# A change to a kernel

A Trainium2 kernel in raw Bass. Each change is traced through the code before it is run; then its result is given, and at the end why.

## The inputs

From the reference program:

~~~python
kernel_name = 'mk_adj_preln_d1_adj_r2_1b1718'
_drawn_inputs = setup_inputs
def setup_inputs(seed: int=0):
    np.random.seed(seed)
    _w = jnp.asarray
    def _rec_inputs():
        import jax
        import jax.numpy as jnp
        _gk = jax.random.key(seed)
        x = -0.0001538 + 1 * jax.random.normal(jax.random.fold_in(_gk, 1), (128, 128, 384), jnp.float32)
        _a = jax.random.bernoulli(jax.random.fold_in(_gk, 2), 0.125, (128, 128, 128))
        _a = jnp.logical_or(_a, jnp.swapaxes(_a, -1, -2))
        _a = jnp.logical_or(_a, jnp.eye(128, dtype=bool))
        adj = _a
        return (x, adj)
    x, adj = _rec_inputs()
    def _L0_gnn_setup():
        import jax, jax.numpy as jnp
        import numpy as np
        B, S, H = (4, 1024, 384)
        NUM_HEADS = 6
        HEAD_SIZE = H // NUM_HEADS
        NEG = -9000000000000000.0
        def _heads(x):
            b, s, _ = x.shape
            return x.reshape(b, s, NUM_HEADS, HEAD_SIZE).transpose(0, 2, 1, 3)
        key = jax.random.key(seed)
        ks = jax.random.split(key, 10)
        seq_inputs = jax.random.normal(ks[0], (B, S, H), dtype=jnp.float32)
        gm = jax.random.randint(ks[1], (B, S, S), 0, 2) > 0
        graph_mask = gm | jnp.eye(S, dtype=bool)[None]
        sc = 1.0 / np.sqrt(H)
        Wq = jax.random.normal(ks[2], (H, H), dtype=jnp.float32) * sc
        bq = jnp.zeros((H,), dtype=jnp.float32)
        Wk = jax.random.normal(ks[3], (H, H), dtype=jnp.float32) * sc
        bk = jnp.zeros((H,), dtype=jnp.float32)
        Wv = jax.random.normal(ks[4], (H, H), dtype=jnp.float32) * sc
        bv = jnp.zeros((H,), dtype=jnp.float32)
        Wf = jax.random.normal(ks[5], (H, H), dtype=jnp.float32) * sc
        bf = jnp.zeros((H,), dtype=jnp.float32)
        return {'seq_inputs': seq_inputs, 'Wq': Wq, 'bq': bq, 'Wk': Wk, 'bk': bk, 'Wv': Wv, 'bv': bv, 'Wf': Wf, 'bf': bf, 'graph_mask': graph_mask}
    _L0_gnn_all = _L0_gnn_setup()
    _L0_gnn_in = {k: v for k, v in _L0_gnn_all.items() if k in ('Wq', 'bq', 'Wk', 'bk', 'Wv', 'bv', 'Wf', 'bf')}
    del _L0_gnn_all
    return {'x': x, 'adj': adj, 'L0_gnn_Wq': _L0_gnn_in['Wq'], 'L0_gnn_bq': _L0_gnn_in['bq'], 'L0_gnn_Wk': _L0_gnn_in['Wk'], 'L0_gnn_bk': _L0_gnn_in['bk'], 'L0_gnn_Wv': _L0_gnn_in['Wv'], 'L0_gnn_bv': _L0_gnn_in['bv'], 'L0_gnn_Wf': _L0_gnn_in['Wf'], 'L0_gnn_bf': _L0_gnn_in['bf']}
def setup_inputs(seed=0):
    import zlib
    import numpy as np
    out = dict(_drawn_inputs(seed))
    spreads = {'L0_gnn_bq': (0.0, 0.8),
     'L0_gnn_bk': (0.0, 0.8),
     'L0_gnn_bv': (0.0, 0.1),
     'L0_gnn_bf': (0.0, 0.1)}
    factors = {}
    for name, (base, spread) in spreads.items():
        noise = np.random.default_rng([zlib.crc32(name.encode()), seed]).standard_normal(out[name].shape)
        drawn = base * np.exp(spread * noise) if base else spread * noise
        out[name] = jnp.asarray(drawn.astype(out[name].dtype))
    for name, factor in factors.items():
        out[name] = (out[name] * factor).astype(out[name].dtype)
    return out
~~~

## The kernel

This version passes the check below. Lines that stand in the diff are not repeated here, as marked.

~~~python
from contextlib import ExitStack
import concourse.bass as bass
# ... lines 3 to 8 stand in the diff
AX = mybir.AxisListType
GRAPHS, NODES, FEAT = 128, 128, 384
HEADS, HEAD = 6, 64
PAIRS = HEADS // 2
KT = FEAT // 128
GROUP = 4
COLS = GROUP * NODES
TILES = 2 * PAIRS
RING = 2 * GROUP
NEG = -9000000000000000.0
# ... lines 19 to 25 stand in the diff
    with ctx:
        def sb(name, shape, dt=F32):
            return ctx.enter_context(nc.sbuf_tensor(name, shape, dt))
        def ps(name, shape):
            return ctx.enter_context(nc.psum_tensor(name, shape, F32))
        def sem(name):
            return ctx.enter_context(nc.semaphore(name))
        w_raw = {n: sb(f"w_raw_{n}", [128, KT, FEAT]) for n in "qkvf"}
        w_hi = {n: sb(f"w_hi_{n}", [128, KT, FEAT], F32R) for n in "qkvf"}
        w_lo = {n: sb(f"w_lo_{n}", [128, KT, FEAT], F32R) for n in "qkvf"}
        qk_bias = sb("qk_bias", [128, 2, PAIRS])
        bv_col = sb("bv_col", [128, KT])
# ... lines 38 to 43 stand in the diff
        x_in = sb("x_in", [128, RING, FEAT])
        x_bias = sb("x_bias", [128, RING, FEAT])
        adj_in = sb("adj_in", [128, 2, GROUP, NODES], U8)
        mask = sb("mask", [128, 2, NODES])
        stats = sb("stats", [128, 2, 6])
        moments = sb("moments", [128, 2, 2])
        rstd = sb("rstd", [128, 2, 2])
        shift = sb("shift", [128, 2, 2])
# ... lines 52 to 58 stand in the diff
        sums = sb("sums", [128, 2, HEADS])
        inv_sums = sb("inv_sums", [128, 2, HEADS])
        pt = sb("pt", [128, HEADS, NODES])
        ct_hi = sb("ct_hi", [128, PAIRS, NODES], F32R)
        ct_lo = sb("ct_lo", [128, PAIRS, NODES], F32R)
        y = sb("y", [128, 2, FEAT])
        ps_s = ps("ps_s", [128, 2, 512])
        ps_pt = ps("ps_pt", [128, 2, 512])
# ... lines 67 to 74 stand in the diff
        ob_ready = sem("ob_ready")
        x_loaded = [sem(f"x_loaded{r}") for r in range(RING)]
        adj_loaded = [sem(f"adj_loaded{p}") for p in range(2)]
        bn_done = sem("bn_done")
        moments_ready = sem("moments_ready")
        rstd_step = sem("rstd_step")
        norm_ready = sem("norm_ready")
        h_ready = sem("h_ready")
        ht_ps = sem("ht_ps")
# ... lines 84 to 89 stand in the diff
        mask_step = sem("mask_step")
        mask_ready = sem("mask_ready")
        scores_ps = sem("scores_ps")
        masked = sem("masked")
        max_ready = sem("max_ready")
        exp_done = sem("exp_done")
        inv_ready = sem("inv_ready")
        probs_ready = sem("probs_ready")
        pt_ps = sem("pt_ps")
        pt_ready = sem("pt_ready")
        ct_ps = sem("ct_ps")
        ct_hi_ready = sem("ct_hi_ready")
        ct_lo_ready = sem("ct_lo_ready")
        proj_ps = sem("proj_ps")
        xb_ready = sem("xb_ready")
        y_ready = sem("y_ready")
        stored = [sem(f"stored{i}") for i in range(2)]
        def valid(u):
            return not isinstance(u, int) or 0 <= u < GRAPHS
# ... lines 109 to 116 stand in the diff
                    slot(base + i, FIRST + i)
            for t in range(LOOP_END, GRAPHS + LATE):
                slot(t, t % RING)
        def turns(u, k, d):
            r = (k + d) % RING
            return 2 * (u - r) + 16
        def group_of(t, k):
            return (k % RING) // GROUP, k % GROUP
        def tiles_of(j):
            return ([0, 1], [2], [3, 4], [5])[j]
        x_rows = x.rearrange("g n f -> n g f")
        out_rows = out.rearrange("g n f -> n g f")
        adj_rows = adj.rearrange("g q k -> q g k")
# ... lines 130 to 143 stand in the diff
                    sp.dma_start(x_in[:, r, :], x_rows[:, bass.ds(u, 1), :].rearrange("n g f -> n (g f)")
                                 ).then_inc(x_loaded[r], 16)
                if k % GROUP == 1 and valid(t + 3):
                    if isinstance(t, int):
                        wait(sp, mask_ready, t - 1)
                    sp.dma_start(adj_in[:, ((k + 3) % RING) // GROUP, :, :], adj_rows[:, bass.ds(t + 3, GROUP), :]
                                 ).then_inc(adj_loaded[((k + 3) % RING) // GROUP], 16)
                if valid(t - LATE):
                    u, r = t - LATE, (k - LATE) % 2
                    wait(sp, y_ready, u + 1)
                    sp.dma_start(out_rows[:, bass.ds(u, 1), :].rearrange("n g f -> n (g f)"), y[:, r, :]
                                 ).then_inc(stored[r], 16)
            slots(sp, slot)
            for r in range(2):
                sp.wait_ge(stored[r], 16 * GRAPHS // 2)
        @block.tensor
        def _(pe):
            mm = nc.tensor.matmul
            def split_product(psum, parts_a, parts_b, inc):
                todo = [(a, b, i) for i in range(KT) for a, b in ((0, 0), (0, 1), (1, 0))]
# ... lines 164 to 176 stand in the diff
                    cols = slice(j * NODES, (j + 1) * NODES)
# ... lines 178 to 188 stand in the diff
                    wait(pe, pt_ready, t - 1)
                    for hd in range(HEADS):
                        bank, at = hd // PAIRS, hd % PAIRS
                        last = nc.tensor.transpose(ps_pt[:, bank, at * NODES:(at + 1) * NODES],
# ... lines 193 to 222 stand in the diff
                    wait(pe, pt_ready, t)
                    wait(pe, ht_lo_ready, min(t + 8, GRAPHS) if isinstance(t, int) else t + 8)
                    for pair in range(PAIRS):
                        for odd in range(2):
                            rows = slice(odd * HEAD, (odd + 1) * HEAD)
                            f = (2 * pair + odd) * HEAD
# ... lines 229 to 237 stand in the diff
                    wait(pe, ct_lo_ready, t)
                    if isinstance(t, int):
                        wait(pe, ht_lo_ready, u)
                    for i in range(KT):
                        last = nc.tensor.transpose(ps_t[:, i * 128:(i + 1) * 128],
                                                   h[:, (k + NORM) % 2, i * 128:(i + 1) * 128], ident[:, :])
                    last.then_inc(ht_ps, 1)
# ... lines 245 to 252 stand in the diff
            slots(pe, slot)
# ... lines 254 to 262 stand in the diff
                    wait(act, pt_ps, t)
                    wait(act, ct_ps, t - 1)
                    activation(pt[:, :, :].rearrange("p (b h) n -> p b (h n)", b=2), ps_pt[:, :, 0:PAIRS * NODES],
                               ACT.Copy).then_inc(pt_ready, 1)
                if valid(t + NORM):
                    u, r = t + NORM, (k + NORM) % RING
                    wait(act, norm_ready, u + 1)
                    wait(act, x_loaded[r], turns(u, k, NORM))
# ... lines 271 to 280 stand in the diff
                    activation(ct_hi[:, :, :].rearrange("p a n -> p (a n)"), ps_t[:, 0:FEAT],
                               ACT.Copy).then_inc(ct_hi_ready, 1)
                if valid(t):
                    b = k % 2
                    wait(act, max_ready, t + 1)
                    wait(act, inv_ready, t - 1)
                    for hd in range(HEADS):
# ... lines 288 to 293 stand in the diff
                    wait(act, ht_ps, u + 1)
                    if j == 0:
                        wait(act, qk_ps, 2 * (t + GROUP))
                        wait(act, v_ps, t + GROUP)
# ... lines 298 to 317 stand in the diff
                    u, r = t - LATE, (k - LATE) % RING
                    wait(dve, proj_ps, u + 1)
                    wait(dve, xb_ready, u + 1)
                    if not isinstance(t, int) or u >= 2:
                        wait(dve, stored[r % 2], 8 * (u - r % 2))
                    tt(y[:, r % 2, :], ps_r[:, 0:FEAT], x_bias[:, r, :], ALU.add).then_inc(y_ready, 1)
                if valid(t):
                    b = k % 2
                    wait(dve, scores_ps, t + 1)
                    wait(dve, mask_ready, t + 1)
                    wait(dve, pt_ps, t - 1)
# ... lines 329 to 335 stand in the diff
                    u, r = t + STATS, (k + STATS) % RING
                    wait(dve, x_loaded[r], turns(u, k, STATS))
                    nc.vector.bn_stats(stats[:, r % 2, :], x_in[:, r, :]).then_inc(bn_done, 1)
                    wait(dve, norm_ready, u - 1)
                    dve.wait_ge(bn_done, u + 1)
                if valid(t):
                    wait(dve, exp_done, t - 1)
                    dve.wait_ge(masked, 2 * t + 2)
                    nc.vector.tensor_reduce(neg_max[:, b, :], s[:, b, :, :], AX.X, ALU.max,
# ... lines 345 to 374 stand in the diff
                    at = slice(ju * NODES, (ju + 1) * NODES)
# ... lines 376 to 382 stand in the diff
            nc.gpsimd.memset(ones[:, :], 1.0).then_inc(pool_const, 1)
            nc.gpsimd.memset(minus_half[:, :], -0.5).then_inc(pool_const, 1)
            pool.wait_ge(pool_const, 3)
# ... lines 386 to 393 stand in the diff
                if valid(t + STATS):
                    wait(pool, moments_ready, t + STATS + 1)
                    wait(pool, h_ready, t + STATS - 1)
                if valid(t + 1):
                    pu, ju = group_of(t + 1, k + 1)
                    if ju == 0:
                        wait(pool, adj_loaded[pu], 2 * (t + 1 - pu * GROUP) + 16)
                    wait(pool, masked, 2 * t)
                if valid(t + XB):
                    r = (k + XB) % RING
                    nc.gpsimd.tensor_tensor(x_bias[:, r, :], x_in[:, r, :], out_bias[:, :], ALU.add
                                            ).then_inc(xb_ready, 1)
                if valid(t + STATS):
                    u, b = t + STATS, (k + STATS) % 2
                    nc.gpsimd.tensor_scalar(rstd[:, b, 0:1], moments[:, b, 1:2], EPS, None, ALU.add
                                            ).then_inc(rstd_step, 1)
                    nc.gpsimd.tensor_scalar(shift[:, b, 0:1], moments[:, b, 0:1], -1.0, None, ALU.mult
                                            ).then_inc(rstd_step, 1)
                if valid(t + 1):
                    nc.gpsimd.tensor_scalar(mask[:, (k + 1) % 2, :], adj_in[:, pu, ju, :], -NEG, NEG,
                                            ALU.mult, ALU.add).then_inc(mask_ready, 1)
                if valid(t + STATS):
                    pool.wait_ge(rstd_step, 3 * u + 2)
                    nc.gpsimd.tensor_tensor(rstd[:, b, 1:2], rstd[:, b, 0:1], minus_half[:, :], ALU.pow
                                            ).then_inc(rstd_step, 1)
                    pool.wait_ge(rstd_step, 3 * u + 3)
                    nc.gpsimd.tensor_tensor(shift[:, b, 1:2], shift[:, b, 0:1], rstd[:, b, 1:2], ALU.mult
                                            ).then_inc(norm_ready, 1)
                if valid(t):
                    b = k % 2
                    wait(pool, inv_ready, t + 1)
# ... lines 425 to 431 stand in the diff
    import concourse.bacc as _bacc
    from concourse import mybir as _mybir
    from concourse.bass_utils import run_bass_kernel_spmd as _run
    nc = _bacc.Bacc("TRN2", target_bir_lowering=False, num_devices=1)
    arrays, args = {}, []
    for name in _INS:
        a = _np.ascontiguousarray(inputs[name])
        arrays[f"in_{name}"] = a
        args.append(nc.dram_tensor(f"in_{name}", a.shape, _mybir.dt.from_np(a.dtype), kind="ExternalInput").ap())
    shape = inputs["x"].shape
    args.append(nc.dram_tensor("out_0", shape, _mybir.dt.float32, kind="ExternalOutput").ap())
    graph_attention(nc, *args)
    r = _run(nc, [arrays], core_ids=[0])
    return r.results[0]["out_0"]
~~~

## The check

Each version is built for the chip and then run in the instruction-level simulator with its race detector on. The run must end, and the outputs must be finite and agree with the reference within bounds. A version can fail by a data race, a semaphore race, a deadlock, NaN or inf, wrong values, a read of memory that it has not written, or a refusal by the build. The simulator fills memory that was never written with NaN and refuses most reads of bytes that still belong to an earlier tile. The race detector takes semaphore waits and drains, with what follows from them, as order. Queue order serves between TensorE's matmuls and transposes, except in the row-tile case below; on another engine it does not order a compute instruction's write after an earlier compute instruction's read, whatever the distance. It also counts as data races, when nothing orders them, two engines on one PSUM bank and 32-partition quadrant, reads included; two matmuls from different row tiles of one tiling mode into one bank and quadrant; and two Pool instructions in which different Q7 cores both read or both write the same 16 partitions, the cores being counted from each operand's start partition. A wait on an engine's compute instruction covers its earlier compute instructions. Most reads of SBUF or PSUM bytes last written under another tensor's name are refused, padding included.

## Change 1, to the kernel above

~~~diff
--- before.py
+++ after.py
@@ -3,6 +3,8 @@
 from concourse import mybir
 F32 = mybir.dt.float32
 F32R = mybir.dt.float32r
+F16 = mybir.dt.float16
+I32 = mybir.dt.int32
 U8 = mybir.dt.uint8
 ALU = mybir.AluOpType
 ACT = mybir.ActivationFunctionType
@@ -19,7 +21,10 @@
 EPS = 1e-5
 SCALE = 1.0 / HEAD ** 0.5
 LOAD, STATS, NORM, LATE = 12, 9, 8, 2
-XB = 6
+XB = 3
+EXPONENT = 0x7F800000
+TOP = 16.0
+TINY = 2.0 ** -100
 FIRST, LOOP_END = 4, 116
 def graph_attention(nc, x, adj, Wq, bq, Wk, bk, Wv, bv, Wf, bf, out):
     ctx = ExitStack()
@@ -38,6 +43,11 @@
         bv_wide = sb("bv_wide", [128, KT, 128])
         bf_row = sb("bf_row", [1, FEAT])
         out_bias = sb("out_bias", [128, FEAT])
+        largest = sb("largest", [128, 2, 3])
+        largest_all = sb("largest_all", [128, 2])
+        power = sb("power", [128, 2])
+        w_scale = sb("w_scale", [128, 2])
+        unscale = sb("unscale", [128, 3])
         ident = sb("ident", [128, 128])
         ones = sb("ones", [128, 128])
         minus_half = sb("minus_half", [128, 1])
@@ -52,7 +62,10 @@
         h = sb("h", [128, 2, FEAT])
         ht_hi = sb("ht_hi", [128, 2, KT, COLS], F32R)
         ht_lo = sb("ht_lo", [128, 2, KT, COLS], F32R)
-        qk = sb("qk", [128, 2, TILES, COLS])
+        q_st = sb("q_st", [128, 2, PAIRS, 2, COLS], F16)
+        k_hi = sb("k_hi", [128, 2, PAIRS, 2, COLS], F16)
+        k_lo = sb("k_lo", [128, 2, PAIRS, 2, COLS], F16)
+        q_low = sb("q_low", [128, COLS], F16)
         v = sb("v", [128, 2, GROUP, FEAT])
         s = sb("s", [128, 2, HEADS, NODES])
         neg_max = sb("neg_max", [128, 2, HEADS])
@@ -67,8 +80,13 @@
         ps_qk = [ps(f"ps_qk{i}", [128, COLS]) for i in range(2)]
         ps_t = ps("ps_t", [128, 512])
         ps_r = ps("ps_r", [128, 512])
-        w_loaded = sem("w_loaded")
-        w_split = sem("w_split")
+        w_loaded = {n: sem(f"w_loaded_{n}") for n in "qkvf"}
+        b_loaded = sem("b_loaded")
+        w_hi_ready = sem("w_hi_ready")
+        w_lo_ready = sem("w_lo_ready")
+        scale_step = sem("scale_step")
+        largest_ready = sem("largest_ready")
+        scale_ready = sem("scale_ready")
         pool_const = sem("pool_const")
         bv_ready = sem("bv_ready")
         ob_ps = sem("ob_ps")
@@ -84,6 +102,8 @@
         ht_hi_ready = sem("ht_hi_ready")
         ht_lo_ready = sem("ht_lo_ready")
         qk_ps = sem("qk_ps")
+        qk_hi_ready = sem("qk_hi_ready")
+        qk_out = sem("qk_out")
         qk_ready = sem("qk_ready")
         v_ps = sem("v_ps")
         v_ready = sem("v_ready")
@@ -109,8 +129,10 @@
         def wait(eng, semaphore, value):
             if not isinstance(value, int) or value > 0:
                 eng.wait_ge(semaphore, value)
-        def slots(eng, slot):
+        def slots(eng, slot, weights=lambda: None):
             for t in range(-LOAD, FIRST):
+                if t == -GROUP:
+                    weights()
                 slot(t, t % RING)
             with eng.Fori(FIRST, LOOP_END - RING + 1, RING) as base:
                 for i in range(RING):
@@ -130,14 +152,20 @@
         block = ctx.enter_context(nc.Block())
         @block.sync
         def _(sp):
-            for n, w in zip("qkvf", (Wq, Wk, Wv, Wf)):
-                sp.dma_start(w_raw[n][:, :, :], w.rearrange("(k p) n -> p k n", p=128)).then_inc(w_loaded, 16)
-            with nc.allow_non_contiguous_dma(reason="three bias vectors, once"):
-                for i, b in enumerate((bq, bk)):
-                    sp.dma_start(qk_bias[:, i, :], b.rearrange("(k p) -> p k", p=128)).then_inc(w_loaded, 16)
-                sp.dma_start(bv_col[:, :], bv.rearrange("(k p) -> p k", p=128)).then_inc(w_loaded, 16)
-            sp.dma_start(bf_row[:, :], bf.rearrange("(a n) -> a n", a=1)).then_inc(w_loaded, 16)
+            def weights():
+                loads = {"v": Wv, "q": Wq, "k": Wk, "f": Wf}
+                for n, w in loads.items():
+                    sp.dma_start(w_raw[n][:, :, :], w.rearrange("(k p) n -> p k n", p=128)).then_inc(w_loaded[n], 16)
+                    if n == "v":
+                        with nc.allow_non_contiguous_dma(reason="three bias vectors, once"):
+                            for i, b in enumerate((bq, bk)):
+                                sp.dma_start(qk_bias[:, i, :], b.rearrange("(k p) -> p k", p=128)
+                                             ).then_inc(b_loaded, 16)
+                            sp.dma_start(bv_col[:, :], bv.rearrange("(k p) -> p k", p=128)).then_inc(b_loaded, 16)
+                        sp.dma_start(bf_row[:, :], bf.rearrange("(a n) -> a n", a=1)).then_inc(b_loaded, 16)
             def slot(t, k):
+                if isinstance(t, int) and t == 3 - LOAD:
+                    weights()
                 if valid(t + LOAD):
                     u, r = t + LOAD, (k + LOAD) % RING
                     wait(sp, xb_ready, u - RING + 1)
@@ -164,13 +192,14 @@
                 for n, (a, b, i) in enumerate(todo):
                     last = mm(psum, parts_a[a](i), parts_b[b](i), start=n == 0, stop=n == len(todo) - 1)
                 last.then_inc(*inc)
-            pe.wait_ge(bv_ready, 1)
+            def output_bias():
+                pe.wait_ge(bv_ready, 1)
+                pe.wait_ge(w_loaded["f"], 16)
+                pe.wait_ge(b_loaded, 64)
+                for i in range(KT):
+                    mm(ps_s[:, 0, 0:FEAT], bv_wide[:, i, :], w_raw["f"][:, i, :], start=i == 0, stop=False)
+                mm(ps_s[:, 0, 0:FEAT], ones[0:1, :], bf_row[:, :], start=False, stop=True).then_inc(ob_ps, 1)
             pe.wait_ge(pool_const, 4)
-            for i in range(KT):
-                mm(ps_r[:, 0:FEAT], bv_wide[:, i, :], w_raw["f"][:, i, :], start=i == 0, stop=False)
-            mm(ps_r[:, 0:FEAT], ones[0:1, :], bf_row[:, :], start=False, stop=True).then_inc(ob_ps, 1)
-            pe.wait_ge(w_split, 8)
-            pe.wait_ge(ob_ready, 1)
             def slot(t, k):
                 p, j = group_of(t, k)
                 if valid(t):
@@ -178,11 +207,13 @@
                     if j == 0:
                         wait(pe, qk_ready, 2 * (t + GROUP))
                     wait(pe, masked, 2 * t)
+                    if isinstance(t, int) and t == 0:
+                        wait(pe, ob_ready, 1)
                     for pair in range(PAIRS):
                         for odd in range(2):
-                            rows = slice(odd * HEAD, (odd + 1) * HEAD)
-                            last = mm(ps_s[:, odd, pair * NODES:(pair + 1) * NODES], qk[rows, p, pair, cols],
-                                      qk[rows, p, PAIRS + pair, cols], start=True, stop=True)
+                            for part in (k_hi, k_lo):
+                                last = mm(ps_s[:, odd, pair * NODES:(pair + 1) * NODES], q_st[:, p, pair, odd, cols],
+                                          part[:, p, pair, odd, cols], start=part is k_hi, stop=part is k_lo)
                     last.then_inc(scores_ps, 1)
                 if valid(t - 1):
                     wait(pe, probs_ready, t)
@@ -193,30 +224,37 @@
                                                    s[:, (k - 1) % 2, hd, :], ident[:, :])
                     last.then_inc(pt_ps, 1)
                 g = t - j + GROUP
+                at_h = slice(j * NODES, (j + 1) * NODES)
+                tiles = tiles_of(j)
+                two = len(tiles) == 2
+                done = t + GROUP
                 def qk_tile(tile):
                     wn, pair = "qk"[tile // PAIRS], tile % PAIRS
                     at = slice(pair * 128, (pair + 1) * 128)
-                    n_slot = g - GROUP + j
-                    two = len(tiles_of(j)) == 2
-                    if two and tile == tiles_of(j)[1]:
-                        wait(pe, qk_ready, 2 * (n_slot + GROUP))
+                    if two and tile == tiles[0]:
+                        wait(pe, v_ready, done)
                     else:
-                        wait(pe, qk_ready, 2 * (n_slot + GROUP) - (1 if not two else 2))
+                        wait(pe, qk_out, 2 * done - (0 if two else 1))
                     split_product(ps_qk[tile % 2][:, :],
                                   [lambda i: w_hi[wn][:, i, at], lambda i: w_lo[wn][:, i, at]],
                                   [lambda i: ht_hi[:, 1 - p, i, :], lambda i: ht_lo[:, 1 - p, i, :]],
                                   (qk_ps, 1 if two else 2))
-                if valid(g):
-                    if j == 0:
-                        wait(pe, ht_hi_ready, g + GROUP)
-                        wait(pe, ht_lo_ready, g + GROUP)
+                def v_tile(psum):
+                    split_product(psum, [lambda i: ht_hi[:, 1 - p, i, at_h], lambda i: ht_lo[:, 1 - p, i, at_h]],
+                                  [lambda i: w_hi["v"][:, i, :], lambda i: w_lo["v"][:, i, :]], (v_ps, 1))
+                if valid(g) and j == 0:
+                    wait(pe, ht_hi_ready, g + GROUP)
+                    wait(pe, ht_lo_ready, g + GROUP)
+                if valid(g) and isinstance(t, int) and t == -GROUP:
+                    wait(pe, w_hi_ready, 1)
+                    wait(pe, w_lo_ready, 1)
+                if valid(g) and two:
                     wait(pe, y_ready, t - 1)
                     if isinstance(t, int):
-                        wait(pe, v_ready, t + GROUP)
-                    at = slice(j * NODES, (j + 1) * NODES)
-                    split_product(ps_r[:, 0:FEAT],
-                                  [lambda i: ht_hi[:, 1 - p, i, at], lambda i: ht_lo[:, 1 - p, i, at]],
-                                  [lambda i: w_hi["v"][:, i, :], lambda i: w_lo["v"][:, i, :]], (v_ps, 1))
+                        wait(pe, v_ready, done)
+                    v_tile(ps_r[:, 0:FEAT])
+                if valid(g) and not two:
+                    qk_tile(tiles[0])
                 if valid(t - 1):
                     pp, jj = group_of(t - 1, k - 1 + RING)
                     wait(pe, v_ready, t)
@@ -229,9 +267,20 @@
                             last = mm(ps_t[rows, pair * NODES:(pair + 1) * NODES], v[:, pp, jj, f:f + HEAD],
                                       pt[:, odd * PAIRS + pair, :], start=True, stop=True)
                     last.then_inc(ct_ps, 1)
-                if valid(g):
-                    for tile in tiles_of(j):
+                if valid(g) and isinstance(t, int) and t == -GROUP:
+                    wait(pe, w_hi_ready, 3)
+                    wait(pe, w_lo_ready, 3)
+                if valid(g) and two:
+                    for tile in tiles:
                         qk_tile(tile)
+                if valid(g) and not two:
+                    wait(pe, qk_out, 2 * done)
+                    v_tile(ps_qk[1 - tiles[0] % 2][:, 0:FEAT])
+                if isinstance(t, int) and t == -GROUP:
+                    output_bias()
+                if isinstance(t, int) and t == 0:
+                    wait(pe, w_hi_ready, 4)
+                    wait(pe, w_lo_ready, 4)
                 if valid(t + NORM):
                     u = t + NORM
                     wait(pe, h_ready, u + 1)
@@ -245,8 +294,9 @@
                 if valid(t - 1):
                     wait(pe, ct_hi_ready, t)
                     wait(pe, ct_lo_ready, t)
-                    wait(pe, v_ready, min(t + 5, GRAPHS) if isinstance(t, int) else t + 5)
-                    if isinstance(t, int):
+                    if two and valid(g):
+                        wait(pe, v_ready, t + GROUP + 1)
+                    else:
                         wait(pe, y_ready, t - 1)
                     split_product(ps_r[:, 0:FEAT], [lambda i: ct_hi[:, i, :], lambda i: ct_lo[:, i, :]],
                                   [lambda i: w_hi["f"][:, i, :], lambda i: w_lo["f"][:, i, :]], (proj_ps, 1))
@@ -254,9 +304,13 @@
         @block.scalar
         def _(act):
             activation = nc.scalar.activation
-            act.wait_ge(w_loaded, 16 * 8)
-            for n in "qkvf":
-                activation(w_hi[n][:, :, :], w_raw[n][:, :, :], ACT.Copy).then_inc(w_split, 1)
+            def weights():
+                for n in "vqkf":
+                    act.wait_ge(w_loaded[n], 16)
+                    if n in "qk":
+                        act.wait_ge(scale_ready, 1)
+                    scale = w_scale[:, "qk".index(n):"qk".index(n) + 1] if n in "qk" else 1.0
+                    activation(w_hi[n][:, :, :], w_raw[n][:, :, :], ACT.Copy, scale=scale).then_inc(w_hi_ready, 1)
             def slot(t, k):
                 p, j = group_of(t, k)
                 if valid(t - 1):
@@ -271,10 +325,25 @@
                     wait(act, ht_ps, u - 1)
                     activation(h[:, r % 2, :], x_in[:, r, :], ACT.Relu, bias=shift[:, r % 2, 1:2],
                                scale=rstd[:, r % 2, 1:2]).then_inc(h_ready, 1)
-                if valid(t + GROUP):
+                tiles = tiles_of(j)
+                two = len(tiles) == 2
+                def v_tile():
                     wait(act, v_ps, t + GROUP + 1)
                     wait(act, ct_ps, t - 3)
-                    activation(v[:, 1 - p, j, :], ps_r[:, 0:FEAT], ACT.Copy).then_inc(v_ready, 1)
+                    psum = ps_r if two else ps_qk[1 - tiles[0] % 2]
+                    activation(v[:, 1 - p, j, :], psum[:, 0:FEAT], ACT.Copy).then_inc(v_ready, 1)
+                def qk_tile(tile):
+                    which, pair = tile // PAIRS, tile % PAIRS
+                    count = 1 if two and tile == tiles[0] else 2
+                    wait(act, qk_ps, 2 * (t + GROUP) + count)
+                    if j == 0 and tile == 0:
+                        wait(act, scores_ps, t)
+                    activation((q_st, k_hi)[which][:, 1 - p, pair, 0, :], ps_qk[tile % 2][:, :], ACT.Identity,
+                               bias=qk_bias[:, which, pair:pair + 1]).then_inc(qk_hi_ready, 1 if two else 2)
+                if valid(t + GROUP) and two:
+                    v_tile()
+                if valid(t + GROUP) and not two:
+                    qk_tile(tiles[0])
                 if valid(t - 1):
                     wait(act, ct_ps, t)
                     wait(act, proj_ps, t - 1)
@@ -288,6 +357,11 @@
                         last = activation(s[:, b, hd, :], s[:, b, hd, :], ACT.Exp, bias=neg_max[:, b, hd:hd + 1],
                                           accum_out=sums[:, b, hd:hd + 1])
                     last.then_inc(exp_done, 1)
+                if valid(t + GROUP) and two:
+                    for tile in tiles:
+                        qk_tile(tile)
+                if valid(t + GROUP) and not two:
+                    v_tile()
                 if valid(t + NORM):
                     u = t + NORM
                     pu, ju = group_of(u, k + NORM)
@@ -298,20 +372,47 @@
                     activation(ht_hi[:, pu, :, ju * NODES:(ju + 1) * NODES],
                                ps_t[:, 0:FEAT].rearrange("p (k n) -> p k n", k=KT),
                                ACT.Copy).then_inc(ht_hi_ready, 1)
-            slots(act, slot)
+            slots(act, slot, weights)
         @block.vector
         def _(dve):
             tt = nc.vector.tensor_tensor
-            dve.wait_ge(w_loaded, 16 * 8)
-            nc.vector.tensor_copy(bv_wide[:, :, :], bv_col[:, :].unsqueeze(2).to_broadcast([128, KT, 128])
-                                  ).then_inc(bv_ready, 1)
-            for i, n in enumerate("qkvf"):
-                dve.wait_ge(w_split, i + 1)
-            for n in "qkvf":
-                dve.wait_ge(w_split, 4)
-                tt(w_lo[n][:, :, :], w_raw[n][:, :, :], w_hi[n][:, :, :].bitcast(F32), ALU.subtract).then_inc(w_split, 1)
-            dve.wait_ge(ob_ps, 1)
-            nc.vector.tensor_copy(out_bias[:, :], ps_r[:, 0:FEAT]).then_inc(ob_ready, 1)
+            scalar = nc.vector.tensor_scalar
+            copy = nc.vector.tensor_copy
+            def low_weights(names):
+                for n in names:
+                    dve.wait_ge(w_hi_ready, "vqkf".index(n) + 1)
+                    scale = w_scale[:, "qk".index(n):"qk".index(n) + 1] if n in "qk" else 1.0
+                    nc.vector.scalar_tensor_tensor(out=w_lo[n][:, :, :], in0=w_raw[n][:, :, :], scalar=scale,
+                                                   in1=w_hi[n][:, :, :].bitcast(F32), op0=ALU.mult, op1=ALU.subtract
+                                                   ).then_inc(w_lo_ready, 1)
+            def weights():
+                dve.wait_ge(b_loaded, 64)
+                copy(bv_wide[:, :, :], bv_col[:, :].unsqueeze(2).to_broadcast([128, KT, 128])).then_inc(bv_ready, 1)
+                for i, n in enumerate("qk"):
+                    dve.wait_ge(w_loaded[n], 16)
+                    nc.vector.tensor_reduce(largest[:, i, 0:1], w_raw[n][:, :, :], AX.XY, ALU.max,
+                                            apply_absolute_value=True).then_inc(scale_step, 1)
+                    nc.vector.tensor_reduce(largest[:, i, 1:2], qk_bias[:, i, :], AX.X, ALU.max,
+                                            apply_absolute_value=True).then_inc(scale_step, 1)
+                dve.wait_ge(scale_step, 4)
+                tt(largest[:, :, 2], largest[:, :, 0], largest[:, :, 1], ALU.max).then_inc(scale_step, 1)
+                low_weights("v")
+                dve.wait_ge(largest_ready, 1)
+                scalar(largest[:, :, 2], largest_all[:, :], TINY, None, ALU.max).then_inc(scale_step, 1)
+                dve.wait_ge(scale_step, 6)
+                scalar(power[:, :].bitcast(I32), largest[:, :, 2].bitcast(I32), EXPONENT, None, ALU.bitwise_and
+                       ).then_inc(scale_step, 1)
+                dve.wait_ge(scale_step, 7)
+                nc.vector.reciprocal(w_scale[:, :], power[:, :]).then_inc(scale_step, 1)
+                scalar(unscale[:, 0:2], power[:, :], 1.0 / TOP, None, ALU.mult).then_inc(scale_step, 1)
+                dve.wait_ge(scale_step, 9)
+                scalar(w_scale[:, :], w_scale[:, :], TOP, None, ALU.mult).then_inc(scale_step, 1)
+                scalar(unscale[:, 2:3], unscale[:, 0:1], unscale[:, 1:2], SCALE, ALU.mult, ALU.mult
+                       ).then_inc(scale_step, 1)
+                dve.wait_ge(scale_step, 11)
+                tt(qk_bias[:, :, :], qk_bias[:, :, :], w_scale[:, :].unsqueeze(2).to_broadcast([128, 2, PAIRS]),
+                   ALU.mult).then_inc(scale_ready, 1)
+                low_weights("qkf")
             def slot(t, k):
                 p, j = group_of(t, k)
                 if valid(t - LATE):
@@ -329,7 +430,8 @@
                     for odd in range(2):
                         nc.vector.scalar_tensor_tensor(
                             out=s[:, b, odd * PAIRS:(odd + 1) * PAIRS, :],
-                            in0=ps_s[:, odd, 0:PAIRS * NODES].rearrange("p (h n) -> p h n", h=PAIRS), scalar=SCALE,
+                            in0=ps_s[:, odd, 0:PAIRS * NODES].rearrange("p (h n) -> p h n", h=PAIRS),
+                            scalar=unscale[:, 2:3],
                             in1=mask[:, b:b + 1, :].to_broadcast([128, PAIRS, NODES]), op0=ALU.mult, op1=ALU.add,
                         ).then_inc(masked, 1)
                 if valid(t + STATS):
@@ -345,30 +447,54 @@
                                             negate=True).then_inc(max_ready, 1)
                 if valid(t + STATS):
                     nc.vector.bn_aggr(moments[:, r % 2, :], stats[:, r % 2, :]).then_inc(moments_ready, 1)
-                def qk_tile(tile):
+                tiles = tiles_of(j)
+                two = len(tiles) == 2
+                def count(tile):
+                    return 2 * (t + GROUP) + (1 if two and tile == tiles[0] else 2)
+                def qk_lower(tile):
                     which, pair = tile // PAIRS, tile % PAIRS
-                    two = len(tiles_of(j)) == 2
-                    n = 2 * (t + GROUP) + (1 if two and tile == tiles_of(j)[0] else 2)
-                    wait(dve, qk_ps, n)
-                    if j == 0 and tile == 0:
-                        wait(dve, scores_ps, t)
-                    nc.vector.tensor_scalar(qk[:, 1 - p, tile, :], ps_qk[tile % 2][:, :],
-                                            qk_bias[:, which, pair:pair + 1], None, ALU.add
-                                            ).then_inc(qk_ready, 1 if two else 2)
+                    wait(dve, qk_hi_ready, count(tile))
+                    upper = (q_st, k_hi)[which][:, 1 - p, pair, 0, :]
+                    lower = q_low[:, :] if which == 0 else k_lo[:, 1 - p, pair, 0, :]
+                    nc.vector.scalar_tensor_tensor(out=lower, in0=ps_qk[tile % 2][:, :],
+                                                   scalar=qk_bias[:, which, pair:pair + 1], in1=upper,
+                                                   op0=ALU.add, op1=ALU.subtract).then_inc(qk_out, 1 if two else 2)
+                def qk_stack(tile):
+                    which, pair = tile // PAIRS, tile % PAIRS
+                    top, bottom = slice(0, HEAD), slice(HEAD, 2 * HEAD)
+                    dve.wait_ge(qk_out, count(tile))
+                    if which == 0:
+                        q = q_st[:, 1 - p, pair, :, :]
+                        copy(q[bottom, 1, :], q[bottom, 0, :])
+                        copy(q[top, 1, :], q_low[bottom, :])
+                        last = copy(q[bottom, 0, :], q_low[top, :])
+                    else:
+                        for part in (k_hi, k_lo):
+                            kk = part[:, 1 - p, pair, :, :]
+                            copy(kk[bottom, 1, :], kk[bottom, 0, :])
+                            copy(kk[top, 1, :], kk[bottom, 0, :])
+                            last = copy(kk[bottom, 0, :], kk[top, 0, :])
+                    last.then_inc(qk_ready, 1 if two else 2)
+                if valid(t + GROUP) and not two:
+                    qk_lower(tiles[0])
                 if valid(t - 1):
                     wait(dve, ct_hi_ready, t)
                     tt(ct_lo[:, :, :].rearrange("p a n -> p (a n)"), ps_t[:, 0:FEAT],
                        ct_hi[:, :, :].rearrange("p a n -> p (a n)").bitcast(F32), ALU.subtract
                        ).then_inc(ct_lo_ready, 1)
-                if valid(t + GROUP):
-                    qk_tile(tiles_of(j)[0])
+                if valid(t + GROUP) and not two:
+                    qk_stack(tiles[0])
                 if valid(t):
                     wait(dve, exp_done, t + 1)
                     wait(dve, probs_ready, t - 1)
                     nc.vector.reciprocal(inv_sums[:, k % 2, :], sums[:, k % 2, :]).then_inc(inv_ready, 1)
-                if valid(t + GROUP):
-                    for tile in tiles_of(j)[1:]:
-                        qk_tile(tile)
+                if valid(t + GROUP) and two:
+                    for tile in tiles:
+                        qk_lower(tile)
+                        qk_stack(tile)
+                if isinstance(t, int) and t == -GROUP:
+                    dve.wait_ge(ob_ps, 1)
+                    copy(out_bias[:, :], ps_s[:, 0, 0:FEAT]).then_inc(ob_ready, 1)
                 if valid(t + NORM):
                     u = t + NORM
                     pu, ju = group_of(u, k + NORM)
@@ -376,7 +502,7 @@
                     wait(dve, ht_hi_ready, u + 1)
                     tt(ht_lo[:, pu, :, at], ps_t[:, 0:FEAT].rearrange("p (k n) -> p k n", k=KT),
                        ht_hi[:, pu, :, at].bitcast(F32), ALU.subtract).then_inc(ht_lo_ready, 1)
-            slots(dve, slot)
+            slots(dve, slot, weights)
         @block.gpsimd
         def _(pool):
             nc.gpsimd.memset(ident[:, :], 0.0).then_inc(pool_const, 1)
@@ -386,8 +512,14 @@
             nc.gpsimd.affine_select(out=ident[:, :], in_=ident[:, :], compare_op=ALU.not_equal, fill=1.0, base=0,
                                     pattern=[[-1, 128]], channel_multiplier=1).then_inc(pool_const, 1)
             pool.wait_ge(pool_const, 4)
-            pool.wait_ge(ob_ready, 1)
+            RMAX = bass.bass_isa.ReduceOp.max
+            def weights():
+                pool.wait_ge(scale_step, 5)
+                nc.gpsimd.partition_all_reduce(largest_all[:, :], largest[:, :, 2], 128, RMAX
+                                               ).then_inc(largest_ready, 1)
             def slot(t, k):
+                if isinstance(t, int) and t == -XB:
+                    pool.wait_ge(ob_ready, 1)
                 if valid(t + XB):
                     wait(pool, h_ready, t + XB + 1)
                     wait(pool, y_ready, t - 1)
@@ -425,7 +557,7 @@
                     nc.gpsimd.tensor_tensor(s[:, b, :, :], s[:, b, :, :],
                                             inv_sums[:, b, :].unsqueeze(2).to_broadcast([128, HEADS, NODES]),
                                             ALU.mult).then_inc(probs_ready, 1)
-            slots(pool, slot)
+            slots(pool, slot, weights)
 _INS = ["x", "adj"] + [f"L0_gnn_{n}" for n in ("Wq", "bq", "Wk", "bk", "Wv", "bv", "Wf", "bf")]
 def kernel(**inputs):
     import numpy as _np
~~~

### Trace

1. Hunks in order.
- `F16`, `I32`; `XB` 6 to 3; `EXPONENT`, `TOP`, `TINY`.
- New SBUF tensors `largest`, `largest_all`, `power`, `w_scale`, `unscale`; `qk` becomes fp16 `q_st`, `k_hi`, `k_lo`, `q_low`.
- Semaphores: `w_loaded[n]`, `b_loaded`, `w_hi_ready`, `w_lo_ready`, `scale_step`, `largest_ready`, `scale_ready`, `qk_hi_ready`, `qk_out`.
- `slots` calls `weights()` before slot -4; SP loads weights at slot -9.
- PE: output bias into `ps_s[:, 0]` at slot -4; scores as two K=128 matmuls; V into `ps_qk` in one-tile slots; new waits.
- ACT: scaled `w_hi`; `qk_tile` writes the fp16 upper part; `v_tile` placed by `two`.
- DVE: scale chain, `qk_lower`, `qk_stack`, `out_bias` copy from `ps_s`.
- Pool: `partition_all_reduce`; `ob_ready` wait at slot -3.

2. Scale chain. Four reduces give `scale_step` 1 to 4; `tt(largest[:, :, 2], ...)` gives 5. Pool waits 5, reads `largest[:, :, 2]`, raises `largest_ready`. DVE overwrites `largest[:, :, 2]` only after `dve.wait_ge(largest_ready, 1)`. Then 6 (max), 7 (mask), 8 and 9 (reciprocal, `unscale[:, 0:2]`), wait 9, 10 and 11, wait 11. Each read follows a wait on its writer. The in-place scaling of `qk_bias` follows the wait for 4, which covers the reduces that read it. ACT reads `w_scale` after `scale_ready`. `low_weights("v")` needs `w_hi_ready` 1, which ACT raises without `scale_ready`, so no cycle forms.

3. Output bias. PE at slot -4 needs `bv_ready` (DVE `weights`), and DVE reads `ps_s[:, 0]` after `ob_ps` 1. The scores at t=0 wait `ob_ready` 1. Pool's first `x_bias` write is at t=-3 (`valid(t + XB)`, u=0), behind `pool.wait_ge(ob_ready, 1)`. PE first reads `w_hi["f"]` in slot 1, after the waits for 4 in slot 0. These close.

4. PSUM `ps_qk`, with done = t+4. Tiles: j=0 [0,1], j=1 [2], j=2 [3,4], j=3 [5].
- t=-4 (done 0): tiles 0, 1 into banks 0, 1; `qk_ps` 1, 2; no waits needed.
- t=-3 (done 1): tile 2 into bank 0 waits `qk_out` 1, DVE's last read of tile 0. V goes to bank 1 after `qk_out` 2.
- t=-2 (done 2): tile 3 into bank 1 waits `v_ready` 2, ACT's copy of that V. Tile 4 into bank 0 waits `qk_out` 4, tile 2.
- t=-1 (done 3): tile 5 into bank 1 waits `qk_out` 5, tile 3; V into bank 0 waits 6, tile 4.
- t=0 (done 4): tile 0 waits `v_ready` 4; tile 1 waits `qk_out` 8, tile 5.
ACT and DVE never share a bank at once: `qk_lower` waits `qk_hi_ready` at `count(tile)`. The last group, t=120 to 123 (done 124 to 127), follows the same pattern.

5. `ps_r`. In a two-tile slot V waits `y_ready` t-1, ACT copies it after `v_ps` t+5, and the projection waits `v_ready` t+5. In a one-tile slot the projection of graph t-1 waits `y_ready` t-1, DVE's read of graph t-2. Each write follows the previous reader.

6. `q_st` across groups. ACT's write at j=0, tile 0 waits `scores_ps` t, covering all scores that read parity `1 - p`; those scores waited `qk_ready`, covering DVE's earlier copies. DVE's writes follow through `qk_hi_ready`. PE reads after `qk_ready` 2(t+4): at t=0 this is 8, the last copy of tile 5, which covers the earlier ones.

7. `qk_stack`, first call at t=-4, tile 0, `which == 0`. After `dve.wait_ge(qk_out, 1)` three DVE copies follow with no wait between them:
- `copy(q[bottom, 1, :], q[bottom, 0, :])` reads `q_st[64:128, 1-p, 0, 0, :]`;
- `copy(q[top, 1, :], q_low[bottom, :])`;
- `copy(q[bottom, 0, :], q_low[top, :])` writes `q_st[64:128, 1-p, 0, 0, :]`.
Does anything order the third copy's write after the first copy's read? The first copy carries no `then_inc`; only `last` increments `qk_ready`, and no wait or drain stands between. The check states that on an engine other than TensorE queue order does not order a compute instruction's write after an earlier compute instruction's read, whatever the distance. The start partitions change between the copies, so the held-instruction model in the Trainium skill, "VectorE: DVE Perf Modes", might delay the third copy on the chip, but the detector takes only semaphore waits and drains as order. The suspicion stands: 64 partitions by 512 fp16 elements are read and then overwritten unordered, on every schedule.

8. The same pattern repeats. For `which == 1`, first at t=-2 with tile 3, `kk[bottom, 0, :]` is read by two copies and written by `last = copy(kk[bottom, 0, :], kk[top, 0, :])`, for both `k_hi` and `k_lo`. Also `q_low`: at t=-4, `qk_stack(0)` reads it and `qk_lower(1)` rewrites it after waiting only `qk_hi_ready` 2. ACT's tile 1 follows `qk_ps` 2, which carries no knowledge of `qk_ready` 1. This is a second unordered write after read, a few instructions later.

9. Values, if program order held. Head 0 stationary is [q_hi; q_lo], moving [k_hi; k_hi] then [k_lo; k_lo], so the sum is the full product. Head 1 is [q_lo; q_hi], equally complete. The `start` of the next pair clears bank bits only after the previous pair's two matmuls. The largest weight or bias is the bias, about 2.4, so power is 2 and the scale 8; scaled q is of order tens, far inside fp16. `unscale[:, 2]` is (2/16)(2/16)/8 and undoes 64.

10. Legality. fp16 outputs go to SBUF, not PSUM. `qk_lower` has one PSUM tensor input. The copies between partitions 0 and 64 have one input each. Both pointer use and immediates in `scalar(unscale[:, 2:3], ...)` are fp32. On `partition_all_reduce`, on fp16 matmul operands in this builder and on `bitwise_and` with an integer immediate, the Trainium skill does not say whether the build accepts them; a refusal cannot be derived from the printed lines.

11. Space per partition. `qk` was 2·6·512·4 = 24576 bytes; the new three are 2·3·2·512·2 = 12288 each, plus 1024, so 37888. Total roughly: weights 55296, x buffers 24576, `ht` 24576, q/k 37888, `v` 12288, `s` 6144, the rest near 20000: about 180000 bytes, well below 208 KiB. PSUM allocation is unchanged at eight banks.

12. Weighing. PSUM hand-offs, the scale chain and the arithmetic close on printed waits. The write after read in `qk_stack` at slot -4, tile 0, is certain on every schedule and ranks first; the `q_low` rewrite comes next, then the K copies at slot -2. A refusal of one of the new instructions would come earlier but is only possible. The forecast is a data race on `q_st`.

Verdict before the run: it fails with a data race (chance of passing: 5 in 100).

### Result

The version failed with a data race.

~~~text
RaceCondition: Single-core race (core 0)
WRITE(q_st) without proper synchronization with prior op READ(q_st) which is DVE instruction #35, but this WRITE is only synchronized with DVE instructions through #34.
Prior Instruction I-2912 : DVE TensorCopy wait:S[qk_out]>=1 out=[dt.float16@q_st_set+393728:[[6144, 64], [1, 512]]] in=[dt.float16@q_st_set+393216:[[6144, 64], [1, 512]]] 
Current Instruction I-2914 : DVE TensorCopy out=[dt.float16@q_st_set+393216:[[6144, 64], [1, 512]]] in=[dt.float16@q_low_set:[[512, 64], [1, 512]]]  update:S[qk_ready]++1
~~~

## Trying a fix

Step 7 found this: DVE instruction #35 is its first copy, reading `q_st` at +393216, which I-2914 rewrites while synchronized only through #34. A repair must order both. Step 8's K copies and its `q_low` rewrite are the same slip, so they are mended too.

~~~diff
--- before.py
+++ after.py
@@ -106,4 +106,5 @@
         qk_out = sem("qk_out")
         qk_ready = sem("qk_ready")
+        qk_moved = sem("qk_moved")
         v_ps = sem("v_ps")
         v_ready = sem("v_ready")
@@ -455,4 +456,6 @@
                     which, pair = tile // PAIRS, tile % PAIRS
                     wait(dve, qk_hi_ready, count(tile))
+                    if which == 0:
+                        wait(dve, qk_ready, count(tile) - (1 if two else 2))
                     upper = (q_st, k_hi)[which][:, 1 - p, pair, 0, :]
                     lower = q_low[:, :] if which == 0 else k_lo[:, 1 - p, pair, 0, :]
@@ -466,6 +469,7 @@
                     if which == 0:
                         q = q_st[:, 1 - p, pair, :, :]
-                        copy(q[bottom, 1, :], q[bottom, 0, :])
+                        copy(q[bottom, 1, :], q[bottom, 0, :]).then_inc(qk_moved, 1 if two else 2)
                         copy(q[top, 1, :], q_low[bottom, :])
+                        dve.wait_ge(qk_moved, count(tile))
                         last = copy(q[bottom, 0, :], q_low[top, :])
                     else:
@@ -473,5 +477,9 @@
                             kk = part[:, 1 - p, pair, :, :]
                             copy(kk[bottom, 1, :], kk[bottom, 0, :])
-                            copy(kk[top, 1, :], kk[bottom, 0, :])
+                            last = copy(kk[top, 1, :], kk[bottom, 0, :])
+                        last.then_inc(qk_moved, 1 if two else 2)
+                        dve.wait_ge(qk_moved, count(tile))
+                        for part in (k_hi, k_lo):
+                            kk = part[:, 1 - p, pair, :, :]
                             last = copy(kk[bottom, 0, :], kk[top, 0, :])
                     last.then_inc(qk_ready, 1 if two else 2)
~~~

`qk_moved` rises by 2 a slot, so `count(tile)` is its exact total after each tile, and the overwriting copies follow every read of the old rows. `qk_lower` waits for the previous tile's `qk_ready`, 0 at the first, before rewriting `q_low`. Each new wait counts only earlier DVE increments, so no cycle forms. The remaining risk is a fault that the early stop hid: another hand-off, a value outside the bounds, or a count in the loop. Chance of passing: 80 in 100.

The patched version passed the check.

The run confirms that the patch cures the races on `q_st`, `k_hi` and `k_lo` and on the `q_low` rewrite with real waits, and the change stays whole; the patched version was not run on a chip. It gives up overlap of `qk_lower` on the next q tile with the copies that read `q_low`. For tile 0 in slots from t=0 that wait adds no order, since PE's `qk_ready` wait already precedes the tile; for tile 1 it orders the rewrite of `q_low` after tile 0's copies. No hunk was tested alone.

## Why change 1 failed

The check's own rule decides: outside TensorE, queue order does not order a compute instruction's write after an earlier compute instruction's read. Before the change, one `tensor_scalar` wrote each tile from PSUM into `qk`, and no Vector instruction read `qk` back or overwrote it in place. There was no scratch like `q_low` either.

Harm on a chip is not settled. By the held-instruction model of the Trainium skill, "VectorE: DVE Perf Modes", the overwriting q copy would be held, because its output starts in another quadrant than the preceding copy's (not run).

The trace in hindsight. Step 7 decided it and named the exact pair of copies, at t=-4, tile 0.

Step 10 holds on the scalars: the pointer, `unscale[:, 1:2]`, and the immediate, `SCALE`, are both fp32.

The run reached the race, so step 10's build doubts about `partition_all_reduce`, the fp16 matmul operands and `bitwise_and` are settled. Step 8's `q_low` and K races were not reported, since the run stopped first; the patched version orders both places, and its pass also bears out the values of step 9 within the bounds. Step 9's "about 2.4" was an estimate, not a printed value.

To carry over. When several same-engine copies rearrange a tile in place, check each copy whose output overlaps an earlier copy's input for an increment on that read, or on a later one, and a wait for it before the write; a drain between them also serves. Check a single scratch buffer reused by consecutive tiles in the same way.
